# A change to a kernel

A Trainium2 kernel in raw Bass. Each change is traced through the code before it is run; then its result is given, and at the end why.

## The inputs

From the reference program:

~~~python
kernel_name = 'mk_decoder_preln_d2_seqx_r4_d5b6ad'
~~~

The reference program's inputs, by name, type and shape:

~~~text
x: float32 [4, 512, 256]
ctx_512: float32 [4, 1024, 128]
L0_attn_Wq: float32 [256, 256]
L0_attn_bq: float32 [256]
L0_attn_Wk: float32 [256, 256]
L0_attn_bk: float32 [256]
L0_attn_Wv: float32 [256, 256]
L0_attn_bv: float32 [256]
L0_xattn_Wk: float32 [256, 256]
L0_xattn_bk: float32 [256]
L0_xattn_Wq: float32 [256, 256]
L0_xattn_bq: float32 [256]
L0_xattn_Wv: float32 [256, 256]
L0_xattn_bv: float32 [256]
L0_xattn_Wck: float32 [128, 256]
L0_xattn_bck: float32 [256]
L0_xattn_Wcq: float32 [256, 256]
L0_xattn_bcq: float32 [256]
L0_xattn_Wcv: float32 [128, 256]
L0_xattn_bcv: float32 [256]
L0_xattn_Wp: float32 [256, 256]
L0_xattn_bp: float32 [256]
L0_ffn_weight: float32 [256, 256]
L0_ffn_bias: float32 [256]
L1_attn_W_qkv: float32 [256, 768]
L1_attn_b_qkv: float32 [768]
L1_attn_W_out: float32 [256, 256]
L1_attn_b_out: float32 [256]
L1_attn_w_sur: float32 [256]
L1_attn_b_sur: float32 []
L1_attn_threshold: float32 []
L1_xattn_ln1_g: float32 [256]
L1_xattn_ln1_b: float32 [256]
L1_xattn_ln2_g: float32 [256]
L1_xattn_ln2_b: float32 [256]
L1_xattn_a1_wq: float32 [16, 256, 32]
L1_xattn_a1_wk: float32 [16, 256, 32]
L1_xattn_a1_wv: float32 [16, 256, 32]
L1_xattn_a1_li1_w: float32 [512, 256]
L1_xattn_a1_li1_b: float32 [256]
L1_xattn_a1_lnx_g: float32 [256]
L1_xattn_a1_lnx_b: float32 [256]
L1_xattn_a1_lny_g: float32 [256]
L1_xattn_a1_lny_b: float32 [256]
L1_xattn_a1_ln3_g: float32 [256]
L1_xattn_a1_ln3_b: float32 [256]
L1_xattn_a1_li2_w: float32 [256, 1024]
L1_xattn_a1_li2_b: float32 [1024]
L1_xattn_a1_li3_w: float32 [1024, 256]
L1_xattn_a1_li3_b: float32 [256]
L1_xattn_a2_wq: float32 [16, 256, 32]
L1_xattn_a2_wk: float32 [16, 128, 32]
L1_xattn_a2_wv: float32 [16, 128, 32]
L1_xattn_a2_li1_w: float32 [512, 256]
L1_xattn_a2_li1_b: float32 [256]
L1_xattn_a2_lnx_g: float32 [256]
L1_xattn_a2_lnx_b: float32 [256]
L1_xattn_a2_lny_g: float32 [128]
L1_xattn_a2_lny_b: float32 [128]
L1_xattn_a2_ln3_g: float32 [256]
L1_xattn_a2_ln3_b: float32 [256]
L1_xattn_a2_li2_w: float32 [256, 1024]
L1_xattn_a2_li2_b: float32 [1024]
L1_xattn_a2_li3_w: float32 [1024, 256]
L1_xattn_a2_li3_b: float32 [256]
L1_ffn_Wg: float32 [256, 8]
L1_ffn_bg: float32 [8]
L1_ffn_W1: float32 [8, 256, 1024]
L1_ffn_b1: float32 [8, 1024]
L1_ffn_W2: float32 [8, 1024, 256]
L1_ffn_b2: float32 [8, 256]
~~~

## The kernel

This version passes the check below. Parts that the changes do not touch are left out, as marked.

~~~python
from contextlib import ExitStack, contextmanager
import concourse.bass as bass
from concourse import mybir
F32 = mybir.dt.float32
BF16 = mybir.dt.bfloat16
U32 = mybir.dt.uint32
ALU = mybir.AluOpType
ACT = mybir.ActivationFunctionType
AX = mybir.AxisListType
P = 128
B, T, C = 4, 512, 256
TC, CC = 1024, 128
QT, KT, CT = T // P, C // P, TC // P
H, J = 16, 4
HG, W = H // J, 32
D16 = C // H
BANK = 512
EPS = 1e-5
# ... lines 19 to 22 left out
GRID_MAX = 7.5
MAGIC = 12582912.0
def build(nc, dram, out):
    ctx = ExitStack()
    with ctx:
        ctx.enter_context(nc.allow_non_contiguous_dma(reason="bias vectors to columns, once"))
        psum = ctx.enter_context(nc.psum_tensor("psum", [P, 8, BANK], F32))
        x5 = nc.dram_tensor("x_after_layers", [B, P, QT, C], F32, kind="Internal").ap()
        ident = ctx.enter_context(nc.sbuf_tensor("ident", [P, P], F32))
        nhalf = ctx.enter_context(nc.sbuf_tensor("nhalf", [P, QT * QT], F32))
# ... lines 33 to 40 left out
def stage(nc, tag, *names):
    with ExitStack() as s:
        sems = [s.enter_context(nc.semaphore(f"{tag}_{n}")) for n in names]
        with nc.Block() as block:
            yield (block, *sems)
        nums = sorted(x.num for x in sems)
        while nums:
# ... lines 48 to 59 stand in the diff
    def on_vector(dve, then, i=0, src=src, row=None):
        if row is not None:
            row(0)
        for t in range(n):
            if row is not None and t + 1 < n:
                row(t + 1)
            if row is not None:
# ... lines 67 to 72 left out
        dve.tensor_scalar(eps_var[:, 0:n], mv[:, 0:n, 1], EPS, None, ALU.add).then_inc(var_ready, 1)
        dve.wait_ge(rstd_ready, i + 1)
    def on_pool(pool, i=0):
        pool.wait_ge(var_ready, i + 1)
        pool.tensor_tensor(rstd[:, 0:n], eps_var[:, 0:n], nhalf[:, 0:n], ALU.pow).then_inc(rstd_ready, 1)
    return on_vector, on_pool
def decoder_layers(nc, es, dram, x5, psum, ident, nhalf, b1c):
    def sb(name, shape, dt=F32):
        return es.enter_context(nc.sbuf_tensor(name, shape, dt))
# ... lines 82 to 91 left out
    wBp = sb("wBp", [P, HG, C])
    colB, colQK = sb("colB", [P, 2, HG]), sb("colQK", [P, 4, HG])
    wC = sb("wC", [P, KT, C])
# ... lines 95 to 102 left out
    R = {n: rows[:, i, :] for i, n in enumerate(
# ... lines 104 to 121 left out
    x, xa, xo = (sb(n, [P, QT, C]) for n in ("x", "xa", "xo"))
    x_pair, c_all = sb("x_pair", [P, 4, T]), sb("c_pair", [P, 2 * TC + 8])
    c_pair = c_all[:, 0:2 * TC].rearrange("p (a n) -> p a n", a=2)
    xh = x_pair[:, 0:2, :].rearrange("p a (b n) -> p (a b) n", n=C)
    xT = x_pair[:, 2:4, :]
    cT, cnT = c_pair[:, 0:1, :], c_pair[:, 1:2, :]
    yT = sb("yT", [P, HG, T])
    stack = sb("stack", [P, 16384], BF16)
    vbig_all, prob_all = sb("vbig", [P, CT * H * W + 8]), sb("prob", [P, 8 * T + 16])
    vbig = vbig_all[:, 0:CT * H * W]
# ... lines 132 to 136 left out
    stats, mv = sb("stats", [P, CT, 6]), sb("mv", [P, CT, 2])
    eps_var, rstd = sb("eps_var", [P, CT]), sb("rstd", [P, CT])
    small, inverse = sb("small", [P, 32]), sb("inverse", [P, QT * J])
    yT2 = yT[:, KT:2 * KT, :]
    work = stack[:, :].bitcast(F32)
    hT = work[:, 0:FT * T].rearrange("p (f n) -> p f n", f=FT)
    V = vbig[:, 0:QT * H * W].rearrange("p (k n) -> p k n", k=QT)
# ... lines 144 to 150 left out
    def load_qkv(eng, i):
# ... lines 152 to 156 left out
        for w, n in ((w1q, "wq"), (w1k, "wk"), (w1v, "wv")) if i == 1 else ((w2q, "wq"),):
            s = dram[f"L1_xattn_a{i}_{n}"].rearrange("h (k p) d -> k p h d", p=P)
            for k in range(w.shape[1]):
                eng.dma_start(w[:, k, :].rearrange("p (h d) -> p h d", d=W), s[k]).then_inc(slot_loaded[i], 16)
# ... lines 161 to 166 left out
    def load_context(eng, which):
        eng.dma_start(context[:, :, :], dram["ctx_512"][which].rearrange("o (t p) c -> p (o t) c", p=P)).then_inc(rows_in, 16)
    def load_x(eng, which):
        eng.dma_start(x[:, :, :], dram["x"][which].rearrange("o (t p) c -> p (o t) c", p=P)).then_inc(rows_in, 16)
    def load_rows(eng, which):
        load_x(eng, which)
# ... lines 173 to 201 stand in the diff
    vectors, expert_biases = yT[0:n_cols, 0, 0:P], yT[0:NE * FT, 1, 0:P]
    unpadded = [work[:, 1024 + i * KT * C:1024 + (i + 1) * KT * C].rearrange("p (k n) -> p k n", k=KT) for i in range(4)]
    n_late = [0]
    with stage(nc, "start", "blanked", "cleared", "shaped", "zeroed", "linear_in", "small_in", "small_turned", "columns",
               "raw_in", "bias_in", "dc", "quant", "turned") as (
            block, blanked, cleared, shaped, zeroed, linear_in, small_in, small_turned, columns,
            raw_in, bias_in, dc, quant, turned):
# ... lines 209 to 213 left out
        def _(sp):
            def late(dst, src):
                sp.dma_start(dst, src).then_inc(loads, 16)
                n_late[0] += 1
            sp.dma_start(xa[:, 0:KT, :], dram["L0_ffn_weight"].rearrange("(k p) n -> p k n", p=P)).then_inc(linear_in, 16)
# ... lines 219 to 287 left out
        def _(dve):
            then = chained(dve, dc)
            dve.memset(columns_in, 0.0).then_inc(blanked, 1)
            dve.memset(ident[:, :], 1.0).then_inc(cleared, 1)
            dve.memset(avg[:, :], float(H) / 128.0).then_inc(cleared, 1)
            dve.memset(prob[:, 2, 0, 0:P], FAR).then_inc(cleared, 1)
            dve.memset(prob[:, 2, 1, 0:P], -BIG).then_inc(cleared, 1)
            dve.memset(ones_f[:, :], 1.0)
            dve.memset(minus_one[:, :], -1.0)
# ... lines 297 to 305 stand in the diff
            dve.tensor_copy(identb[:, :], ident[:, :])
            dve.tensor_copy(hide_below[:, :], prob[:, 2, 0, 0:P])
            dve.tensor_copy(hide_above[:, :], prob[:, 2, 1, 0:P])
# ... lines 309 to 312 left out
            dve.tensor_tensor(colB[:, 0, :], colB[:, 0, :], colB[:, 1, :], ALU.add)
        @block.tensor
        def _(pe):
# ... lines 316 to 318 left out
            pe.transpose(psum[:, KT + 1, 0:NE * FT], expert_biases, ident[0:NE * FT, 0:NE * FT]).then_inc(small_turned, 1)
            pe.wait_ge(quant, 1)
# ... lines 321 to 324 left out
    def keep_running(pe, times, bank, at=3 * P):
        for _ in range(times):
            pe.matmul(psum[:, bank, at:at + P], ident[:, :], ident[:, :], start=True, stop=True, skip_group_check=True)
    def norm(tag, src, dst=None, turns=(), gain=None, n=QT, width=C, also=None, first=None, more=(), idle=(0, 0),
             beside=None):
        kts = width // P
        passes = [(src, dst, gain)] + list(more)
        jobs, before, loading = first or ((), None, None)
        names = ("dc", "var_ready", "rstd_ready", "normed", "turned", "raw_turned", "summed", "made",
                 "prepared", "pc", "beside_summed")
        with stage(nc, tag, *names) as (block, dc, var_ready, rstd_ready, normed, turned, raw_turned,
# ... lines 336 to 340 left out
                def _(sp):
                    loading(sp)
            @block.gpsimd
            def _(pool):
                if before is not None:
                    before(pool, chained(pool, pc))
                    pool.sem_inc(prepared, 1)
                for i in range(len(passes)):
                    on_pool(pool, i)
            @block.vector
            def _(dve):
# ... lines 352 to 361 left out
                for i, (src_, dst_, gain_) in enumerate(passes):
# ... lines 363 to 367 left out
                    for t in range(n):
                        ins = dve.tensor_scalar(dst_[:, t, :], src_[:, t, :], mv[:, t, 0:1], rstd[:, t:t + 1],
# ... lines 370 to 428 left out
    def products(tag, jobs, before=None, start_wait=None, storing=None):
# ... lines 430 to 454 left out
            def _(act):
                evacuate(act, "act")
            @block.vector
            def _(dve):
                if before is not None:
                    dve.wait_ge(prepared, 1)
                evacuate(dve, "dve")
            @block.gpsimd
            def _(pool):
                if before is not None:
                    before(pool, chained(pool, pc))
                    pool.sem_inc(prepared, 1)
            if storing is not None:
                @block.sync
                def _(sp):
                    for t in range(QT):
                        sp.wait_ge(dve_free, t + 1)
                        storing(sp, t).then_inc(stored, 16)
                    sp.wait_ge(stored, 16 * QT)
    ROWS = 96
    def into_rows(dst, resid, lhs, w, n=C):
        jobs = []
        for t in range(QT):
            pairs = [(lhs[:, k, t * P:(t + 1) * P], w[:, k, :]) for k in range(w.shape[1])]
            def f(eng, bank, t=t):
                return eng.tensor_tensor(dst[:, t, :], bank, resid[:, t, :], ALU.add)
            jobs.append(("dve", pairs, n, f))
        return jobs
    def add_rows(dst, *parts):
        def before(pool, then):
            for part in parts:
                for t in range(QT):
                    p_ = part[:, t, :] if len(part.shape) == 3 else part
                    ins = pool.tensor_tensor(dst[:, t, :], dst[:, t, :], p_, ALU.add)
                then(ins)
        return before
# ... lines 491 to 505 left out
    def whole_heads(tag, q, k, v, V, n_keys, QTg, KTg, MQ, MK, anti=False, wait=None, loading=None, terms=None):
        (wq, srcQ), (wk, srcK), wv = q, k, v
        kts, halves, scale = n_keys // P, n_keys // BANK, W ** -0.5
# ... lines 509 to 516 left out
        first = of_group(0)
# ... lines 518 to 524 left out
        BEHIND = 4
# ... lines 526 to 553 left out
        before = list(range(n_before))
# ... lines 555 to 577 left out
        with stage(nc, tag, "projected", "taken", "split_by_pool", "stored", "placed_a", "placed_b", "measured", "freed",
# ... lines 579 to 768 left out
            def _(dve):
# ... lines 770 to 805 left out
                for n, (g, kt) in enumerate(steps):
# ... lines 807 to 809 left out
                    if g and s < 4:
# ... lines 811 to 814 left out
                        then(dve.reciprocal(rs[:, part], rs[:, part]))
                        if s == 3:
                            dve.tensor_tensor(yT[:, g - 1, :], ob[:, :], rs[:, :], ALU.mult).then_inc(divided, 1)
                    if s == kts - 1 and g + 1 < HG:
                        dve.wait_ge(weighed, n + 1)
# ... lines 820 to 826 stand in the diff
        units = [(t, j, h) for t in range(QT) for j in range(J) for h in range(halves)]
        NU, nm = len(units), QT * J
        def of_group(g):
# ... lines 830 to 832 left out
        first, twos = of_group(0), kts // 2
        jobs = first + of_group(1) + of_tiles(0, twos // 2) + of_group(2) + of_group(3) + of_tiles(twos // 2, twos)
        if ready:
            first = [("q", 0, 0)]
# ... lines 837 to 839 left out
        BEHIND = 4
        quads = [(t, h) for t in range(QT) for h in range(halves)]
        events = [("quad", 0, u) for u in range(len(quads))]
        for g in range(1, HG):
            mine = [("one", g, u) for u in range(NU)]
            behind = BEHIND if g > 1 else 0
# ... lines 846 to 872 left out
        before = list(range(n_before))
# ... lines 874 to 898 left out
        with stage(nc, tag, "projected", "taken", "split_by_pool", "stored", "placed_a", "placed_b", "measured", "freed",
# ... lines 900 to 923 left out
            def _(pe):
# ... lines 925 to 945 left out
                def event(i):
# ... lines 947 to 956 left out
                    if kind == "quad":
# ... lines 958 to 964 left out
                        for j in range(J):
                            r = W * j
                            last = pe.matmul(psum[:, b0 + j, 0:n], QTg[r:r + W, g, t * P:(t + 1) * P],
                                             KTg[r:r + W, g, h * BANK:h * BANK + n], start=not causal, stop=True,
                                             skip_group_check=True)
# ... lines 970 to 977 left out
                    pe.matmul(ring(i)[:, 0:n], MQ[0:ROWS, g % 2, j, t * P:(t + 1) * P],
                              MK[0:ROWS, g % 2, j, h * BANK:h * BANK + n], start=not causal, stop=True,
                              skip_group_check=True).then_inc(measured, 1)
# ... lines 981 to 1023 left out
                pe.wait_ge(taken, len(jobs))
# ... lines 1025 to 1027 left out
                for n, (g, kt) in enumerate(steps):
                    if n + 1 < len(steps):
                        score(n + 1)
                    if kt == 1 and g:
# ... lines 1032 to 1045 stand in the diff
            def _(act):
                act.preload_act_table_set("natural_log_exp_and_others")
                def keys_to_high(g):
                    if g >= 3:
                        act.wait_ge(stored, 64 * (g - 2))
                    for h in range(halves):
                        act.copy(high("k", g, h), whole("k", g, h)).then_inc(keys_high, 1)
                for i, (kind, g, h) in enumerate(jobs):
                    act.wait_ge(projected, i + 1)
                    bank = bank_of(i)
                    if kind == "v":
# ... lines 1057 to 1059 left out
                        last.then_inc(taken, 1)
# ... lines 1061 to 1065 left out
                    if g == 0:
                        act.activation(whole(kind, g, h), bank, ACT.Identity, bias=bias).then_inc(taken, 1)
# ... lines 1068 to 1071 left out
                    act.activation(high(kind, g, h), bank, ACT.Identity, bias=bias).then_inc(taken, 1)
                    if ready and g == 1:
                        keys_to_high(1)
                for n, (g, kt) in enumerate(steps):
                    q0 = first_query(kt)
                    for p in range(2):
# ... lines 1078 to 1081 left out
                        act.activation(prob[:, i % 4, :, q0:T], psum[:, 2 * p:2 * p + 2, q0:T], ACT.Exp,
                                       scale=scale).then_inc(exped, 1)
            @block.gpsimd
            def _(pool):
                pool.memset(pad[:, :, :], 0.0).then_inc(pads_zero, 1)
                for kind, g, h in splits:
                    if ready and kind == "k":
                        pool.wait_ge(keys_high, (g - 1) * halves + h + 1)
                    else:
# ... lines 1091 to 1096 stand in the diff
                            i = 2 * n + p
                            pool.wait_ge(exped, i + 1)
                            d = prob[:, i % 4, :, kt * P:(kt + 1) * P]
                            pool.affine_select(d, d, [[0, 2], [1, P]], ALU.is_ge, 0.0, base=0,
                                               channel_multiplier=-1).then_inc(masked, 1)
            @block.vector
            def _(dve):
                then = chained(dve, dc)
                def event(i):
                    kind, g, u = events[i]
                    dve.wait_ge(measured, i + 1)
                    if kind == "turn":
                        dve.tensor_tensor(QTg[:, g, :], QTg[:, g, :], ring(i), ALU.add).then_inc(freed, 1)
                        return
                    if kind == "quad":
# ... lines 1112 to 1114 left out
                        dve.tensor_reduce(found[:, c:c + J], psum[:, b0:b0 + 4, 0:keys_of(t)], AX.X, ALU.max).then_inc(freed, 1)
# ... lines 1116 to 1130 left out
                dve.memset(V[:, :, :].rearrange("p t (h w) -> p (t h) w", w=W)[:, :, D16:W], 1.0).then_inc(pads_one, 1)
                for ev in before + early:
                    event(ev)
                for n, (g, kt) in enumerate(steps):
# ... lines 1135 to 1138 left out
                    if kt == 3 and g:
                        divide(dve, then, g - 1, spread_in, divided, 0, add)
                    for ev in during[n][1]:
                        event(ev)
                    if kt == kts - 1:
                        dve.wait_ge(weighed, n + 1)
# ... lines 1145 to 1150 stand in the diff
                             start=True, stop=True, skip_group_check=True)
        last.then_inc(gathered, 1)
    def invert(dve, g, gathered, inverted):
        dve.wait_ge(gathered, g + 1)
        dve.reciprocal(inverse[:, :], psum[:, 6 + g % 2, 0:QT * J]).then_inc(inverted, 1)
        dve.wait_ge(inverted, 2 * g + 1)
        dve.tensor_copy(rs.rearrange("p (m w) -> p m w", w=W),
                        inverse[:, :].unsqueeze(2).to_broadcast([P, QT * J, W])).then_inc(inverted, 1)
# ... lines 1159 to 1164 left out
    def divide(dve, then, g, spread_in, divided, g0=0, add=None):
        bank = psum[:, 6 + g % 2, :]
        dve.wait_ge(spread_in, g + 1)
        if add is None:
            dve.tensor_tensor(yT[:, g0 + g, :], ob[:, :], bank, ALU.mult).then_inc(divided, 1)
        else:
            then(dve.tensor_tensor(ob[:, :], ob[:, :], bank, ALU.mult))
            dve.scalar_tensor_tensor(yT[:, g0 + g, :], ob[:, :], add[:, g0 + g:g0 + g + 1],
                                     yT[:, g0 + g, :], ALU.add, ALU.add).then_inc(divided, 1)
        dve.wait_ge(divided, g + 1)
    e = Shared()
# ... lines 1176 to 1182 stand in the diff
        dram, hT, ident, into_rows, load_qkv
    e.mlp_loaded, e.nc, e.norm, e.ob, e.gather_sums, e.invert, e.spread_inverses, e.divide, e.identb = \
        mlp_loaded, nc, norm, ob, gather_sums, invert, spread_inverses, divide, identb
    e.mv, e.eps_var, e.rstd = mv, eps_var, rstd
# ... lines 1187 to 1190 left out
    e.parts2, e.prob, e.products, e.psum,  e.quantise, e.stats, e.hide_below = \
        parts2, prob, products, psum, quantise, stats, hide_below
    e.q_stack, e.rs, e.rscale, e.scal, e.scale, e.slot_loaded, e.sm, e.small = \
        q_stack, rs, rscale, scal, scale, slot_loaded, sm, small
    e.vbig, e.w1k, e.w1q, e.w1v, e.w2k = \
# ... lines 1196 to 1198 left out
    e.wBp, e.wBq, e.wBv, e.wC, e.wD, e.wDo, e.w_li1 = \
        wBp, wBq, wBv, wC, wD, wDo, w_li1
    e.w_li2, e.w_li3, e.w_sur, e.work, e.x, e.x5, e.xT = \
        w_li2, w_li3, w_sur, work, x, x5, xT
    e.xa, e.xh, e.xo, e.yT, e.yT2 = \
# ... lines 1204 to 1207 left out
    e.x_pair, e.c_all, e.vbig_all, e.prob_all, e.parts_all = x_pair, c_all, vbig_all, prob_all, parts_all
# ... lines 1209 to 1212 left out
        def _(sp):
            sp.wait_ge(slot_loaded[0], 48)
            sp.wait_ge(rows_in, 32)
def batch(e, b):
    nc, dram, psum, R, Ccol, ident = e.nc, e.dram, e.psum, e.R, e.Ccol, e.ident
    x, xh, xa, xo, xT, yT2, yT = e.x, e.xh, e.xa, e.xo, e.xT, e.yT2, e.yT
    one = bass.ds(b, 1)
    following = bass.ds((b + 1) & (B - 1), 1)
# ... lines 1221 to 1227 stand in the diff
    work, stack = e.work, e.stack
    e.whole_heads("e1", (e.w1q, xT), (e.w1k, yT2), e.w1v, e.V, T,
                  work[:, 0:2048].rearrange("p (g n) -> p g n", g=HG), work[:, 2048:4096].rearrange("p (g n) -> p g n", g=HG),
                  stack[:, 8192:12288].rearrange("p (s j n) -> p s j n", s=2, j=J),
                  stack[:, 12288:16384].rearrange("p (s j n) -> p s j n", s=2, j=J),
                  anti=True, wait=(e.slot_loaded[1], 96), loading=lambda sp: e.load_qkv(sp, 2))
    clear(nc, e.slot_loaded[1])
    mlp_unit(e, 1, xa, then_norms=((R["L1_xattn_ln2_g"], R["L1_xattn_ln2_b"]),
# ... lines 1236 to 1243 left out
    mlp_unit(e, 2, xa, storing=lambda sp, t: sp.dma_start(x5[:, t, :], xa[:, t, :]), following=following)
def clear(nc, sem):
    nc.all_engine_barrier(sems_to_clear=range(sem.num, sem.num + 1))
def load_mlp(e, eng, i):
    eng.dma_start(e.w_li2[:, :, :], e.dram[f"L1_xattn_a{i}_li2_w"].rearrange("(k p) n -> p k n", p=P)).then_inc(e.mlp_loaded, 16)
    eng.dma_start(e.w_li3[:, :, :], e.dram[f"L1_xattn_a{i}_li3_w"].rearrange("(k p) n -> p k n", p=P)).then_inc(e.mlp_loaded, 16)
def twice_normed(e, first, gain, turns):
    nc, psum, ident, x, xh, xa = e.nc, e.psum, e.ident, e.x, e.xh, e.xa
    stats, mv, eps_var, rstd = e.stats, e.mv, e.eps_var, e.rstd
    jobs, row, _none = first
    N = 2 * P
    HALVES = ((0, 1), (2, 3))
    with stage(nc, "Do", "prepared", "joined", "added", "dc", "var_ready", "rstd_ready", "normed", "turned") as (
# ... lines 1257 to 1273 left out
        def _(act):
            for h in range(2):
                act.wait_ge(turned, h + 1)
                for target, g, b_ in turns:
                    for k in range(KT):
                        act.activation(target[:, k, h * N:(h + 1) * N], psum[:, h, k * N:(k + 1) * N], ACT.Identity,
                                       bias=b_[:, k:k + 1], scale=g[:, k:k + 1])
        @block.gpsimd
        def _(pool):
            for t in range(QT):
                pool.tensor_tensor(x[:, t, :], x[:, t, :], row, ALU.add).then_inc(prepared, 1)
            for h in range(2):
                s = slice(2 * h, 2 * h + 2)
                for i in range(2):
                    pool.wait_ge(var_ready, 2 * h + i + 1)
                    pool.tensor_tensor(rstd[:, s], eps_var[:, s], e.nhalf[:, 0:2], ALU.pow).then_inc(rstd_ready, 1)
        @block.vector
        def _(dve):
            then = chained(dve, dc)
            def join(t):
                dve.wait_ge(joined, t + 1)
                dve.wait_ge(prepared, t + 1)
                jobs[t][1](dve, psum[:, 4 + t, 0:C]).then_inc(added, 1)
                dve.wait_ge(added, t + 1)
                return dve.bn_stats(stats[:, t, :], x[:, t, :])
            def variance(h, factor, shift):
                for t in HALVES[h]:
                    last = dve.bn_aggr(mv[:, t, :], stats[:, t, :])
                then(last)
                s = slice(2 * h, 2 * h + 2)
                dve.tensor_scalar(eps_var[:, s], mv[:, s, 1], factor, shift, ALU.mult, ALU.add).then_inc(var_ready, 1)
# ... lines 1305 to 1318 left out
            def normalise(h):
                dve.wait_ge(rstd_ready, 2 * h + 2)
                for t in HALVES[h]:
                    dve.tensor_scalar(xh[:, t, :], xa[:, t, :], mv[:, t, 0:1], rstd[:, t:t + 1],
                                      ALU.subtract, ALU.mult).then_inc(normed, 1)
# ... lines 1324 to 1333 left out
def mlp_unit(e, i, target, storing=None, then_norms=None, following=None):
    nc, psum, ident, R, Ccol = e.nc, e.psum, e.ident, e.R, e.Ccol
    a = f"L1_xattn_a{i}_"
    w_li1, xo, xa, xh, xT, hT, yT = e.w_li1[i - 1], e.xo, e.xa, e.xh, e.xT, e.hT, e.yT
    stats, mv, eps_var, rstd = e.stats, e.mv, e.eps_var, e.rstd
    ln3_g, ln3_b, li2_b = Ccol[a + "ln3_g"], Ccol[a + "ln3_b"], Ccol[a + "li2_b"]
    N = 2 * P
    HALVES = ((0, 1), (2, 3))
# ... lines 1342 to 1344 left out
    FALL = (2, 3, 4, 5)
    parts = [xa, R[a + "li3_b"]] + ([e.x] if i == 2 else [])
# ... lines 1347 to 1377 left out
            def join(t):
                for k in range(HG):
                    if k == HG - 1:
                        pe.wait_ge(yT_in, t + 1)
                    last = pe.matmul(psum[:, t, 0:C], yT[:, k, t * P:(t + 1) * P], w_li1[:, k, :],
                                     start=(k == 0), stop=(k == HG - 1))
                last.then_inc(joined, 1)
            def turn(h, round_, bank):
                pe.wait_ge(normed, QT * round_ + 2 * h + 2)
                for k in range(KT):
                    for t in HALVES[h]:
                        c = k * N + t % 2 * P
                        last = pe.transpose(psum[:, bank, c:c + P], xh[:, t, k * P:(k + 1) * P], ident[:, :])
                last.then_inc(turned, 1)
# ... lines 1392 to 1459 left out
            def inverse_root(n, h):
                pool.wait_ge(var_ready, n)
                s = slice(2 * h, 2 * h + 2)
                pool.tensor_tensor(rstd[:, s], eps_var[:, s], e.nhalf[:, 0:2], ALU.pow).then_inc(rstd_ready, 1)
# ... lines 1464 to 1487 left out
            def join(t):
                dve.wait_ge(joined, t + 1)
                dve.wait_ge(prepared, t + 1)
                dve.tensor_tensor(xo[:, t, :], psum[:, t, 0:C], xo[:, t, :], ALU.add).then_inc(added, 1)
                dve.wait_ge(added, t + 1)
                return dve.bn_stats(stats[:, t, :], xo[:, t, :])
            def variance(h):
                for t in HALVES[h]:
                    last = dve.bn_aggr(mv[:, t, :], stats[:, t, :])
                then(last)
                s = slice(2 * h, 2 * h + 2)
                dve.tensor_scalar(eps_var[:, s], mv[:, s, 1], EPS, None, ALU.add).then_inc(var_ready, 1)
            def normalise(n, h, src):
                dve.wait_ge(rstd_ready, n)
                for t in HALVES[h]:
                    dve.tensor_scalar(xh[:, t, :], src[:, t, :], mv[:, t, 0:1], rstd[:, t:t + 1],
                                      ALU.subtract, ALU.mult).then_inc(normed, 1)
# ... lines 1505 to 1544 left out
    nc, psum, ident, x, xh, xT = e.nc, e.psum, e.ident, e.x, e.xh, e.xT
    qkv = e.vbig[:, 0:QT * 3 * C].rearrange("p (t n) -> p t n", t=QT)
    context, cn, cT, cnT = e.context, e.normed_context, e.cT, e.cnT
    N = 2 * P
    HALVES = ((0, 1), (2, 3))
    stats = e.scr[:, 0:6 * QT].rearrange("p (t s) -> p t s", s=6)
    mv = e.scr[:, 32:32 + 2 * QT].rearrange("p (t s) -> p t s", s=2)
    eps_var, rstd = e.scr[:, 48:48 + QT], e.scr[:, 64:64 + QT]
    parts = [(t, n0, n) for t in range(QT) for n0, n in ((0, 2 * C), (2 * C, C))]
# ... lines 1554 to 1586 left out
        def _(act):
            act.wait_ge(raw_turned, 1)
            act.copy(cT.rearrange("p k (a n) -> p (k a) n", n=BANK), psum[:, 6:8, :]).then_inc(raw_in, 1)
            for h in range(2):
                act.wait_ge(turned, h + 1)
                act.copy(xT[:, :, h * N:(h + 1) * N], psum[:, h, :].rearrange("p (k n) -> p k n", k=KT)).then_inc(xT_in, 1)
            act.wait_ge(cn_turned, 1)
            act.activation(cnT.rearrange("p k (a n) -> p (k a) n", n=BANK), psum[:, 6:8, :], ACT.Identity,
                           bias=affine[1][:, 0:1], scale=affine[0][:, 0:1])
        @block.gpsimd
        def _(pool):
            for h in range(2):
                s = slice(2 * h, 2 * h + 2)
                pool.wait_ge(var_ready, h + 1)
                pool.tensor_tensor(rstd[:, s], eps_var[:, s], e.nhalf[:, 0:2], ALU.pow).then_inc(rstd_ready, 1)
            pool.wait_ge(var_ready, 3)
            pool.tensor_tensor(e.rstd[:, 0:CT], e.eps_var[:, 0:CT], e.nhalf[:, 0:CT], ALU.pow).then_inc(rstd_ready, 1)
# ... lines 1604 to 1615 left out
            def normalise(h):
                dve.wait_ge(rstd_ready, h + 1)
                for t in HALVES[h]:
                    dve.tensor_scalar(xh[:, t, :], x[:, t, :], mv[:, t, 0:1], rstd[:, t:t + 1],
                                      ALU.subtract, ALU.mult).then_inc(normed, 1)
# ... lines 1621 to 1647 left out
def landmark_attention(e):
    nc, psum, x, ident = e.nc, e.psum, e.x, e.ident
# ... lines 1650 to 1662 left out
    HALVES = ((0, 1), (2, 3))
# ... lines 1664 to 1669 left out
    with stage(nc, "Asm", "keyed", "keys_by_act", "keys_by_dve", "maxed", "exped", "dc", "soft", "turned", "copied", "lm", "lm_in", "k2",
# ... lines 1671 to 1675 left out
        def _(sp):
            sp.wait_ge(e.loads, 16 * e.n_late)
            e.load_kv(sp)
        @block.vector
        def _(dve):
# ... lines 1681 to 1696 left out
            for t in range(QT):
                ins = dve.tensor_tensor(k3[:, t, :], half(t, 1), half(t, 2), ALU.mult)
# ... lines 1699 to 1774 left out
def standard_attention(e):
    x, xT, V, Vc = e.x, e.xT, e.V, e.Vc
    work, stack, colQK, psum = e.work, e.stack, e.colQK, e.psum
    ready = 2
    def late_values(pe, summed):
        for a in range(ready):
            for i in range(2):
                last = pe.matmul(psum[:, 4 + a, i * C:(i + 1) * C], e.cT[:, 0, (CT - 2 * ready + 2 * a + i) * P:(CT - 2 * ready + 2 * a + i + 1) * P],
                                 e.wBcv[:, 0, :], start=True, stop=True)
            last.then_inc(summed, 1)
    def take_late_values(act, summed):
        for a in range(ready):
            act.wait_ge(summed, a + 1)
            for i in range(2):
# ... lines 1789 to 1794 stand in the diff
                   stack[:, 12288:16384].rearrange("p (s j n) -> p s j n", s=2, j=J), causal=True)
# ... lines 1796 to 1856 stand in the diff
    raw = e.prob[:, :, :, :].rearrange("p a b n -> p (a b n)")[:, 0:QT * 2 * C].rearrange("p (t n) -> p t n", t=QT)
    rawv = raw.rearrange("p t (i h d) -> p t i h d", i=2, d=D16)
    square = [xo[:, 2 * i:2 * i + 2, :].rearrange("p a n -> p (a n)") for i in range(2)] + \
        [e.cT[:, 0, i * 2 * C:(i + 1) * 2 * C] for i in range(2)]
    imp, spike = e.small[:, 0:4], e.small[:, 4:8]
    nmin, root, small_c, small_s, big_c, big_s = (e.vbig[:, VW + i * NV:VW + (i + 1) * NV] for i in range(6))
# ... lines 1863 to 1968 left out
        def _(sp):
            e.load_qkv(sp, 1)
# ... lines 1971 to 2181 left out
    jobs = []
    for t in range(QT):
        pairs = [(e.yT[:, g, t * P:(t + 1) * P], e.wDo[:, g, :]) for g in range(HG)]
        def f(eng, bank, t=t):
# ... lines 2186 to 2188 left out
NTL, TL = B * T * 2 // 256 + NE - 1, 256
def mixture(nc, es, dram, x5, out, psum, ident, nhalf, b1c):
    def sb(name, shape, dt=F32):
        return es.enter_context(nc.sbuf_tensor(name, shape, dt))
    NT = B * QT
# ... lines 2194 to 2214 left out
    count_u, counted = sb("count_u", [P, 24], U32), sb("counted", [P, 24])
# ... lines 2216 to 2219 left out
    stats, mv = sb("mstats", [P, NT, 6]), sb("mmv", [P, NT, 2])
    eps_var, rstd = sb("mev", [P, NT]), sb("mrstd", [P, NT])
# ... lines 2222 to 2236 left out
        def _(sp):
            for b in range(B):
                sp.dma_start(xs[:, b * QT:(b + 1) * QT, :], x5[b]).then_inc(batch_in[b], 16)
            sp.dma_start(wg[:, :, :], dram["L1_ffn_Wg"].rearrange("(k p) n -> p k n", p=P)).then_inc(in_, 16)
            sp.dma_start(bg[:, :], dram["L1_ffn_bg"].partition_broadcast(P)).then_inc(in_, 16)
            sp.dma_start(b2s[:, :], dram["L1_ffn_b2"]).then_inc(in_, 16)
            sp.wait_ge(in_, 16 * 3)
# ... lines 2244 to 2276 left out
            def normalise(b):
                dve.wait_ge(rstd_ready, b + 1)
                for t in range(b * QT, (b + 1) * QT):
                    dve.tensor_scalar(xn[0][:, t, 0:C], xs[:, t, :], mv[:, t, 0:1], rstd[:, t:t + 1],
                                      ALU.subtract, ALU.mult).then_inc(normed, 1)
# ... lines 2282 to 2398 left out
        def _(act):
            act.wait_ge(ready, 1)
            act.activation(ex[:, :, :], lg[:, :, :], ACT.Exp).then_inc(exped, 1)
            for i in range(4):
                act.wait_ge(turned, i + 1)
                act.copy(combT[:, i * T:(i + 1) * T], psum[0:NE, i, :]).then_inc(exped, 1)
# ... lines 2405 to 2423 left out
        def _(pool):
            pool.wait_ge(placed, 1)
            pool.wait_ge(cleared, n_cleared)
            for t in range(NT):
                for i in range(2):
                    pool.indirect_dma_start(out=x_sorted[:, :], out_offset=bass.IndirectOffsetOnAxis(
                        ap=pos[:, i, t:t + 1], axis=0), in_=xn[i][:, t, :], in_offset=None).then_inc(sent, 16)
# ... lines 2431 to 2470 left out
        def _(pool):
            for t in range(NTL):
                for a in range(halves):
                    pool.wait_ge(yready, halves * t + a + 1)
                    pool.indirect_dma_start(out=y_rows[:, :], out_offset=bass.IndirectOffsetOnAxis(
                        ap=xg[:, t % XS, a, C + 1:C + 2].bitcast(U32), axis=0), in_=yg[:, t % 2, a, :],
                        in_offset=None).then_inc(y_out[t % 2], 16)
# ... lines 2478 to 2558 left out
def kernel(**inputs):
# ... lines 2560 to 2564 left out
    for name, a in inputs.items():
# ... lines 2566 to 2569 left out
        dram[name] = nc.dram_tensor(f"in_{name}", a.shape, mybir.dt.from_np(a.dtype), kind="ExternalInput").ap()
# ... lines 2571 to 2574 left out
~~~

## The check

Each version is built for the chip and then run in the instruction-level simulator with its race detector on. The run must end, and the outputs must be finite and agree with the reference within bounds. A version can fail by a data race, a semaphore race, a deadlock, NaN or inf, wrong values, a read of memory that it has not written, or a refusal by the build. The simulator fills memory that was never written with NaN and refuses most reads of bytes that still belong to an earlier tile.

## Change 1, to the kernel above

~~~diff
--- before.py
+++ after.py
@@ -48,12 +48,13 @@
             n = next((i for i, v in enumerate(nums) if v != nums[0] + i), len(nums))
             nc.all_engine_barrier(sems_to_clear=range(nums[0], nums[0] + n))
             nums = nums[n:]
-def chained(eng, sem):
-    count = [0]
+def chained(eng, sem, behind=0, count=None):
+    count = [0] if count is None else count
     def then(ins):
         count[0] += 1
         ins.then_inc(sem, 1)
-        eng.wait_ge(sem, count[0])
+        if count[0] > behind:
+            eng.wait_ge(sem, count[0] - behind)
     return then
 def norm_stats(nc, tag, src, stats, mv, rstd, eps_var, nhalf, n, sems):
     chain, var_ready, rstd_ready = sems
@@ -173,29 +174,44 @@
         load_context(eng, which)
     def spread(v):
         return v.partition_broadcast(P)
-    def quantise(dve, then, src, n, a, b_, c_, amax, scale, rscale):
-        nb = n * C // 32
-        s3 = src.rearrange("p t (b e) -> p (t b) e", e=32)
-        a3 = a.rearrange("p t (b e) -> p (t b) e", e=32)
-        wide3 = [P, nb, 32]
-        then(dve.tensor_reduce(amax, s3, AX.X, ALU.max, apply_absolute_value=True))
-        then(dve.tensor_scalar(scale, amax, 1.0 / GRID_MAX, 1e-30, ALU.mult, ALU.max))
-        then(dve.reciprocal(rscale, scale))
-        then(dve.tensor_tensor(a3, s3, rscale.unsqueeze(2).to_broadcast(wide3), ALU.mult))
-        then(dve.tensor_tensor(b_, a, a, ALU.mult))
-        dve.tensor_scalar(c_, b_, 4.0, -4.0, ALU.is_ge, ALU.mult)
-        then(dve.tensor_scalar(src, b_, 16.0, -2.0, ALU.is_ge, ALU.mult))
-        then(dve.scalar_tensor_tensor(b_, c_, 8.0, src, ALU.add, ALU.add))
-        then(dve.tensor_scalar(c_, c_, -1.0 / 32.0, 0.125, ALU.mult, ALU.add))
-        then(dve.scalar_tensor_tensor(c_, src, -0.125, c_, ALU.mult, ALU.add))
-        then(dve.tensor_tensor(a, a, b_, ALU.mult))
-        then(dve.tensor_scalar(src, a, MAGIC, None, ALU.add))
-        then(dve.tensor_scalar(src, src, MAGIC, None, ALU.subtract))
-        then(dve.tensor_tensor(b_, src, a, ALU.subtract))
-        then(dve.tensor_scalar(b_, b_, 0.5, None, ALU.is_ge))
-        then(dve.tensor_tensor(src, src, b_, ALU.subtract))
-        then(dve.tensor_tensor(src, src, c_, ALU.mult))
-        then(dve.tensor_tensor(s3, s3, scale.unsqueeze(2).to_broadcast(wide3), ALU.mult))
+    def quantise(dve, then, settled, parts, done):
+        def blocks(v):
+            return v.rearrange("p t (b e) -> p (t b) e", e=32)
+        def per_block(v, n):
+            return v.unsqueeze(2).to_broadcast([P, n * C // 32, 32])
+        for src, n, a, b_, c_, amax, scale, rscale in parts:
+            then(dve.tensor_reduce(amax, blocks(src), AX.X, ALU.max, apply_absolute_value=True))
+        for src, n, a, b_, c_, amax, scale, rscale in parts:
+            then(dve.tensor_scalar(scale, amax, 1.0 / GRID_MAX, 1e-30, ALU.mult, ALU.max))
+        for src, n, a, b_, c_, amax, scale, rscale in parts:
+            then(dve.reciprocal(rscale, scale))
+        for src, n, a, b_, c_, amax, scale, rscale in parts:
+            then(dve.tensor_tensor(blocks(a), blocks(src), per_block(rscale, n), ALU.mult))
+        for src, n, a, b_, c_, amax, scale, rscale in parts:
+            then(dve.tensor_tensor(b_, a, a, ALU.mult))
+        for src, n, a, b_, c_, amax, scale, rscale in parts:
+            then(dve.tensor_scalar(c_, b_, 4.0, -4.0, ALU.is_ge, ALU.mult))
+        for src, n, a, b_, c_, amax, scale, rscale in parts:
+            then(dve.tensor_scalar(src, b_, 16.0, -2.0, ALU.is_ge, ALU.mult))
+        for src, n, a, b_, c_, amax, scale, rscale in parts:
+            then(dve.scalar_tensor_tensor(b_, c_, 8.0, src, ALU.add, ALU.add))
+        for src, n, a, b_, c_, amax, scale, rscale in parts:
+            then(dve.tensor_scalar(c_, c_, 1.0 / 32.0, -0.125, ALU.mult, ALU.add))
+        for src, n, a, b_, c_, amax, scale, rscale in parts:
+            then(dve.scalar_tensor_tensor(c_, src, 0.125, c_, ALU.mult, ALU.add))
+        for src, n, a, b_, c_, amax, scale, rscale in parts:
+            then(dve.tensor_tensor(a, a, b_, ALU.mult))
+        for src, n, a, b_, c_, amax, scale, rscale in parts:
+            then(dve.tensor_scalar(src, a, MAGIC, None, ALU.add))
+        for src, n, a, b_, c_, amax, scale, rscale in parts:
+            then(dve.scalar_tensor_tensor(b_, src, MAGIC, a, ALU.subtract, ALU.subtract))
+        for src, n, a, b_, c_, amax, scale, rscale in parts:
+            then(dve.scalar_tensor_tensor(src, b_, 0.5, src, ALU.is_ge, ALU.subtract))
+        for src, n, a, b_, c_, amax, scale, rscale in parts:
+            then(dve.scalar_tensor_tensor(src, src, MAGIC, c_, ALU.add, ALU.mult))
+        settled()
+        for src, n, a, b_, c_, amax, scale, rscale in parts:
+            dve.tensor_tensor(blocks(src), blocks(src), per_block(scale, n), ALU.mult).then_inc(done, 1)
     amax, scale, rscale = (ob[:, i * 32:(i + 1) * 32] for i in range(3))
     n_rows = n_cols + 6 * HG
     columns_in = yT[0:n_rows, 0, 0:P]
@@ -297,9 +313,9 @@
             dve.memset(ones_b[:, :], 1.0)
             dve.memset(nhalf[:, :], -0.5)
             dve.wait_ge(linear_in, 16)
-            quantise(dve, then, xa[:, 0:KT, :], KT, xo[:, 0:KT, :], xh[:, 0:KT, :],
-                     work[:, 0:KT * C].rearrange("p (t n) -> p t n", t=KT), amax[:, 0:16], scale[:, 0:16], rscale[:, 0:16])
-            dve.sem_inc(quant, 1)
+            quantise(dve, then, lambda: None, [(xa[:, 0:KT, :], KT, xo[:, 0:KT, :], xh[:, 0:KT, :],
+                                  work[:, 0:KT * C].rearrange("p (t n) -> p t n", t=KT),
+                                  amax[:, 0:16], scale[:, 0:16], rscale[:, 0:16])], quant)
             dve.wait_ge(shaped, 5)
             strips = ident[:, :].rearrange("p (j w) -> p j w", w=W)
             dve.tensor_copy(pads_of[:, :], strips[:, :, D16])
@@ -820,7 +836,8 @@
                         if g:
                             dve.wait_ge(divided, g)
                         dve.tensor_copy(ob[:, :], psum[:, 6, :]).then_inc(values_lifted, 1)
-    def narrow_heads(tag, q, k, v, V, n_keys, QTg, KTg, MQ, MK, causal=False, add=None, ready=0):
+    def narrow_heads(tag, q, k, v, V, n_keys, QTg, KTg, MQ, MK, causal=False, add=None, ready=0,
+                     next_products=(), beside=None):
         (wq, bq, srcQ), (wk, bk, srcK), wv = q, k, v
         kts, halves, scale = n_keys // P, n_keys // BANK, D16 ** -0.5
         steps = [(g, kt) for g in range(HG) for kt in range(kts)]
@@ -1032,14 +1049,25 @@
                         gather(g - 1)
                     for ev in during[n][0]:
                         event(ev)
+                    if g == HG - 1 and kt >= 4:
+                        if kt == 4 and next_products:
+                            pe.wait_ge(divided, HG - 1)
+                        for t, k in next_products[2 * kt - 8:2 * kt - 6]:
+                            join_attention(pe, t, k)
                     weigh(n)
                     if kt == 2 and g:
                         spread_inverses(pe, g - 1, inverted, spread_in)
                     for ev in during[n][1]:
                         event(ev)
-                keep_running(pe, 3, 3)
+                for t, k in next_products[8:10]:
+                    join_attention(pe, t, k)
+                if not next_products:
+                    keep_running(pe, 3, 3)
                 gather(HG - 1)
-                keep_running(pe, 2, 3)
+                for t, k in next_products[10:]:
+                    join_attention(pe, t, k)
+                if not next_products:
+                    keep_running(pe, 2, 3)
                 spread_inverses(pe, HG - 1, inverted, spread_in)
                 keep_running(pe, 6, 3)
             @block.scalar
@@ -1091,6 +1119,8 @@
                         pool.wait_ge(taken, jobs.index((kind, g, h)) + 1)
                     pool.tensor_tensor(middle(kind, g, h), whole(kind, g, h), high(kind, g, h),
                                        ALU.subtract).then_inc(split_by_pool, 1)
+                if beside is not None:
+                    beside(pool)
                 if causal:
                     for n, (g, kt) in enumerate(steps):
                         for p in range(2):
@@ -1145,6 +1175,9 @@
                         dve.tensor_copy(ob[:, :], psum[:, 6 + g % 2, :]).then_inc(lifted, 1)
                 invert(dve, HG - 1, gathered, inverted)
                 divide(dve, then, HG - 1, spread_in, divided, 0, add)
+    def join_attention(pe, t, k):
+        return pe.matmul(psum[:, 4 + t // 2, t % 2 * C:(t % 2 + 1) * C], yT[:, k, t * P:(t + 1) * P], wBp[:, k, :],
+                         start=(t % 2 == 0 and k == 0), stop=(k == HG - 1), skip_group_check=True)
     def gather_sums(pe, g, gathered):
         for t in range(QT):
             last = pe.matmul(psum[:, 6 + g % 2, t * J:(t + 1) * J], ob[:, t * P:(t + 1) * P], pads_of[:, :],
@@ -1176,7 +1209,7 @@
     e.Ccol, e.R, e.ROWS, e.V, e.Vc, e.add_rows, e.amax = \
         Ccol, R, ROWS, V, Vc, add_rows, amax
     e.whole_heads, e.stack, e.colQK, e.nhalf, e.minus_one = whole_heads, stack, colQK, nhalf, minus_one
-    e.keep_running = keep_running
+    e.keep_running, e.join_attention = keep_running, join_attention
     e.narrow_heads, e.avg, e.bA, e.bD, e.cT, e.cnT, e.colB = \
         narrow_heads, avg, bA, bD, cT, cnT, colB
     e.dram, e.hT, e.ident, e.into_rows, e.load_qkv = \
@@ -1221,7 +1254,9 @@
     a2 = "L1_xattn_a2_"
     beginning(e, (Ccol[a2 + "lny_g"], Ccol[a2 + "lny_b"]))
     landmark_attention(e)
-    last_products = hyperbolic_attention(e, fp6_linear(e, standard_attention(e)))
+    standard_attention(e)
+    fp6_linear(e)
+    last_products = hyperbolic_attention(e)
     a1 = "L1_xattn_a1_"
     twice_normed(e, last_products, (R["L1_xattn_ln1_g"], R["L1_xattn_ln1_b"]),
                  [(xT, Ccol[a1 + "lnx_g"], Ccol[a1 + "lnx_b"]), (yT2, Ccol[a1 + "lny_g"], Ccol[a1 + "lny_b"])])
@@ -1789,6 +1824,9 @@
                 act.copy(Vc[:, CT - 2 * ready + 2 * a + i, :].rearrange("p (h w) -> p h w", w=W)[:, :, 0:D16],
                          psum[:, 4 + a, i * C:(i + 1) * C].rearrange("p (h w) -> p h w", w=D16))
     e.norm("n2", x, e.xh, turns=[(xT, None, None)], idle=(8, 5), beside=(late_values, take_late_values))
+    def add_bias(pool):
+        for t in range(QT):
+            pool.tensor_tensor(x[:, t, :], x[:, t, :], e.R["L0_xattn_bp"], ALU.add)
     e.narrow_heads("Ba", (e.wBq, colQK[:, 0, :], xT), (e.wBk, colQK[:, 1, :], xT), e.wBv, V, T,
                    work[:, 0:2048].rearrange("p (g n) -> p g n", g=HG), work[:, 2048:4096].rearrange("p (g n) -> p g n", g=HG),
                    stack[:, 8192:12288].rearrange("p (s j n) -> p s j n", s=2, j=J),
@@ -1796,61 +1834,148 @@
     e.narrow_heads("Bca", (e.wBcq, colQK[:, 2, :], xT), (e.wBck, colQK[:, 3, :], e.cT), e.wBcv, Vc, TC,
                    work[:, 0:2048].rearrange("p (g n) -> p g n", g=HG), e.context_keys,
                    stack[:, 12288:16384].rearrange("p (s j n) -> p s j n", s=2, j=J),
-                   stack[:, 4096:12288].rearrange("p (s j n) -> p s j n", s=2, j=J), add=e.colB[:, 0, :], ready=ready)
-    return e.into_rows(x, x, e.yT, e.wBp), e.add_rows(x, e.R["L0_xattn_bp"]), lambda sp: load_mlp(e, sp, 1)
-def fp6_linear(e, first):
-    nc, psum, x, xh = e.nc, e.psum, e.x, e.xh
-    e.norm("Bo", x, xh, first=first)
-    sc = [e.vbig[:, i * QT * C:(i + 1) * QT * C].rearrange("p (t n) -> p t n", t=QT) for i in range(3)]
+                   stack[:, 4096:12288].rearrange("p (s j n) -> p s j n", s=2, j=J), add=e.colB[:, 0, :], ready=ready,
+                   next_products=[(t, k) for t in range(QT) for k in range(HG - 1)], beside=add_bias)
+def fp6_linear(e):
+    nc, psum, x, xh, xT, ident, R = e.nc, e.psum, e.x, e.xh, e.xT, e.ident, e.R
+    stats, mv, eps_var, rstd = e.stats, e.mv, e.eps_var, e.rstd
+    N = 2 * P
+    HALVES = ((0, 1), (2, 3))
+    scratch = [e.vbig[:, i * QT * C:(i + 1) * QT * C].rearrange("p (t n) -> p t n", t=QT) for i in range(3)]
     keys = e.work[:, 4096:8192].rearrange("p (g n) -> p g n", g=HG)
     values = e.work[:, 0:4096].rearrange("p (t n) -> p t n", t=CT)
     jobs = [("k", g, h) for g in range(HG) for h in range(2)] + [("v", t, 0) for t in range(CT)]
-    with stage(nc, "Cq", "dc", "quant", "turned", "projected", "taken") as (
-            block, dc, quant, turned, projected, taken):
+    nb = N // 16
+    def tiles(v, h):
+        return v[:, 2 * h:2 * h + 2, :]
+    def blocks(v, h):
+        return v[:, h * nb:(h + 1) * nb]
+    def of_half(h):
+        return psum[:, 4 + h, :].rearrange("p (t n) -> p t n", t=2)
+    with stage(nc, "Cq", "joined", "added", "var_ready", "rstd_ready", "dc", "normed", "biased", "quant", "turned", "xT_in", "summed",
+               "projected", "taken", "x_turned") as (
+            block, joined, added, var_ready, rstd_ready, dc, normed, biased, quant, turned, xT_in, summed,
+            projected, taken, x_turned):
         @block.sync
         def _(sp):
+            load_mlp(e, sp, 1)
             sp.wait_ge(taken, 2 * HG)
             sp.dma_start(e.a2_keys, e.work[:, 4096:8192]).then_inc(e.a2_stored, 16)
             sp.wait_ge(taken, len(jobs))
             sp.dma_start(e.a2_values, e.work[:, 0:4096]).then_inc(e.a2_stored, 16)
-        @block.vector
-        def _(dve):
-            then = chained(dve, dc)
-            e.quantise(dve, then, xh[:, :, :], QT, *sc, e.amax, e.scale, e.rscale)
-            dve.sem_inc(quant, 1)
         @block.tensor
         def _(pe):
+            def turn(h, bank):
+                for k in range(KT):
+                    for t in HALVES[h]:
+                        c = k * N + t % 2 * P
+                        last = pe.transpose(psum[:, bank, c:c + P], xh[:, t, k * P:(k + 1) * P], ident[:, :])
+                return last
+            for h in range(2):
+                for t in HALVES[h]:
+                    last = e.join_attention(pe, t, HG - 1)
+                last.then_inc(joined, 1)
             pe.wait_ge(e.kv_loaded, 32)
             for i, (kind, g, h) in enumerate(jobs):
                 if i >= 4:
                     pe.wait_ge(taken, i - 3)
-                bank = psum[:, 2 + i % 4, :]
+                bank = psum[:, i % 4, :]
                 if kind == "k":
                     last = pe.matmul(bank, e.w2k[:, 0, g * P:(g + 1) * P], e.cnT[:, 0, h * BANK:(h + 1) * BANK],
                                      start=True, stop=True)
                 else:
                     last = pe.matmul(bank, e.cnT[:, 0, g * P:(g + 1) * P], e.w2v[:, 0, :], start=True, stop=True)
                 last.then_inc(projected, 1)
-            pe.wait_ge(quant, 1)
-            for t in range(QT):
-                for k in range(KT):
-                    last = pe.transpose(psum[:, k, t * P:(t + 1) * P], xh[:, t, k * P:(k + 1) * P], e.ident[:, :])
-            last.then_inc(turned, 1)
+            pe.wait_ge(taken, len(jobs))
+            e.keep_running(pe, 20, 0)
+            for h in range(2):
+                pe.wait_ge(quant, h + 1)
+                turn(h, 6 + h).then_inc(turned, 1)
+            for h in range(2):
+                pe.wait_ge(xT_in, h + 1)
+                pe.wait_ge(added, h + 1)
+                for t in HALVES[h]:
+                    for k in range(KT):
+                        last = pe.matmul(of_half(h)[:, t % 2, :], xT[:, k, t * P:(t + 1) * P], e.wC[:, k, :],
+                                         start=(t % 2 == 0 and k == 0), stop=(k == KT - 1), skip_group_check=True)
+                last.then_inc(summed, 1)
+            for h in range(2):
+                e.keep_running(pe, (10, 4)[h], 0)
+                pe.wait_ge(normed, 2 * QT - 2 + 2 * h)
+                turn(h, 6 + h).then_inc(x_turned, 1)
+            e.keep_running(pe, 6, 0)
         @block.scalar
         def _(act):
             for i, (kind, g, h) in enumerate(jobs):
                 act.wait_ge(projected, i + 1)
-                bank = psum[:, 2 + i % 4, :]
+                bank = psum[:, i % 4, :]
                 if kind == "v":
                     act.copy(values[:, g, :], bank).then_inc(taken, 1)
                     continue
                 act.copy(keys[:, g, h * BANK:(h + 1) * BANK], bank).then_inc(taken, 1)
-            act.wait_ge(turned, 1)
-            act.copy(e.xT[:, :, :], psum[:, 0:KT, :])
-    return e.into_rows(x, x, e.xT, e.wC), e.add_rows(x, e.R["L0_ffn_bias"]), None
-def hyperbolic_attention(e, first):
+            for h in range(2):
+                act.wait_ge(turned, h + 1)
+                act.copy(xT[:, :, h * N:(h + 1) * N], psum[:, 6 + h, :].rearrange("p (k n) -> p k n", k=KT)).then_inc(xT_in, 1)
+            for h in range(2):
+                act.wait_ge(x_turned, h + 1)
+                act.copy(xT[:, :, h * N:(h + 1) * N], psum[:, 6 + h, :].rearrange("p (k n) -> p k n", k=KT))
+        @block.gpsimd
+        def _(pool):
+            def inverse_root(n, h):
+                pool.wait_ge(var_ready, n)
+                s = slice(2 * h, 2 * h + 2)
+                pool.tensor_tensor(rstd[:, s], eps_var[:, s], e.nhalf[:, 0:2], ALU.pow).then_inc(rstd_ready, 1)
+            inverse_root(1, 0)
+            inverse_root(2, 1)
+            for h in range(2):
+                pool.wait_ge(normed, 2 * h + 2)
+                for t in HALVES[h]:
+                    ins = pool.tensor_tensor(x[:, t, :], x[:, t, :], R["L0_ffn_bias"], ALU.add)
+                ins.then_inc(biased, 1)
+            inverse_root(3, 0)
+            inverse_root(4, 1)
+        @block.vector
+        def _(dve):
+            counted = [0]
+            then = chained(dve, dc, 0, counted)
+            then_other_half = chained(dve, dc, 1, counted)
+            def join(h):
+                dve.tensor_tensor(tiles(x, h), of_half(h), tiles(x, h), ALU.add).then_inc(added, 1)
+            def variance(h, n):
+                dve.wait_ge(added, n)
+                for t in HALVES[h]:
+                    last = dve.bn_stats(stats[:, t, :], x[:, t, :])
+                then(last)
+                for t in HALVES[h]:
+                    last = dve.bn_aggr(mv[:, t, :], stats[:, t, :])
+                then(last)
+                s = slice(2 * h, 2 * h + 2)
+                dve.tensor_scalar(eps_var[:, s], mv[:, s, 1], EPS, None, ALU.add).then_inc(var_ready, 1)
+            def normalise(h, n):
+                dve.wait_ge(rstd_ready, n)
+                for t in HALVES[h]:
+                    dve.tensor_scalar(xh[:, t, :], x[:, t, :], mv[:, t, 0:1], rstd[:, t:t + 1],
+                                      ALU.subtract, ALU.mult).then_inc(normed, 1)
+            for h in range(2):
+                dve.wait_ge(joined, h + 1)
+                join(h)
+            for h in range(2):
+                variance(h, h + 1)
+            for h in range(2):
+                normalise(h, h + 1)
+            dve.wait_ge(normed, QT)
+            e.quantise(dve, then_other_half, lambda: dve.wait_ge(dc, counted[0]),
+                       [(tiles(xh, h), 2) + tuple(tiles(v, h) for v in scratch) +
+                        tuple(blocks(v, h) for v in (e.amax, e.scale, e.rscale)) for h in range(2)], quant)
+            for h in range(2):
+                dve.wait_ge(summed, h + 1)
+                dve.wait_ge(biased, h + 1)
+                join(h)
+                variance(h, h + 3)
+            for h in range(2):
+                normalise(h, h + 3)
+def hyperbolic_attention(e):
     nc, psum, x, V, ident, xo, xT = e.nc, e.psum, e.x, e.V, e.ident, e.xo, e.xT
-    e.norm("Co", x, e.xh, first=first, turns=[(xT, None, None)], idle=(11, 5))
     VW, NV = QT * H * W, QT * 2 * H
     QS, KS = (e.work[:, i * 2048:(i + 1) * 2048].rearrange("p (g n) -> p g n", g=HG) for i in range(2))
     wide = [e.work[:, i * 2048:(i + 1) * 2048].rearrange("p (t h w) -> p t h w", t=QT, h=H) for i in (2, 3)]
~~~

### Trace

1. Hunks in order.
- `chained` gains `behind` and a shareable `count`.
- `quantise` becomes a loop over `parts` with `settled` and `done`, and its constants change sign.
- The start stage passes one part, with `quant` as `done`.
- `narrow_heads` gains `next_products` (PE, banks 4 and 5) and `beside` (Pool).
- `join_attention` is new and reads `yT` and `wBp`.
- `batch` calls `standard_attention`, `fp6_linear` and `hyperbolic_attention` separately.
- `add_bias` adds to `x` in Bca.
- `fp6_linear` absorbs norms Bo and Co in stage Cq, using banks 0 to 7 and new semaphores.

2. Quantise arithmetic: does the sign change alter values? Take a block element with b_ = a² ≥ 16. Then c_ = -4 and src = -2, so b_ = -4 + 8 - 2 = 2, as before. Old c_: 0.125 + 0.125 + 0.25 = 0.5. New c_: -4/32 - 0.125 = -0.25, then -2·0.125 - 0.25 = -0.5. For b_ < 4 the new c_ is -0.125 against 0.125. So c_ is exactly negated. Rounding: src = r + MAGIC, and `scalar_tensor_tensor(b_, src, MAGIC, a, ALU.subtract, ALU.subtract)` gives r - a, as before. Next, (b_ >= 0.5) - src = ind - r - MAGIC; these are integers near 1.5·2^23, exact in fp32. Then (that + MAGIC)·c_ = -(r - ind)·(-c) = (r - ind)·c. The same value results; a zero may carry a minus sign, which is harmless. The order (in0 op0 scalar) op1 in1 matches `divide`, where `add` is the scalar.

3. Does `behind=1` leave a read-after-write open on DVE? The Trainium skill's VectorE page says the DRAIN does not make a same-engine read-after-write safe, so a wait is needed. With two parts, op k goes to part 0 (count c-1) then part 1 (count c); after the latter the wait is dc ≥ c-1, so part 0's op k is complete before its op k+1. After op k+1 of part 0 (count c+1) the wait is dc ≥ c, which covers part 1's op k. VectorE is strict FIFO and every increment on `dc` comes from DVE, so the value c-1 names one instruction. The c_ op formerly lacked a `then` and now has one. Parts use disjoint tiles: xh tiles 0-1 and 2-3, scratch likewise, amax columns 0:16 and 16:32. `settled` waits for the full count before the final multiply.

4. The shared count: `then` and `then_other_half` both take `counted`. The first phase makes 4 `then` calls, each waiting fully. The first quantise reduce makes 5 and waits for 4. The second phase goes on from the same list. Counts agree.

5. Start stage: `then` has behind 0 and `settled` is a no-op. The last multiply is preceded by a full wait and increments `quant` once; the tensor engine waits for 1. Formerly DVE also waited on that multiply. The printed DVE lines after it touch `strips`, `pads_of`, `identb`, masks and `colB`, not `xa` or `scale`. Lines 309 to 312 are left out.

6. Shapes: n = 2 gives 2·256/32 = 16 blocks and `nb = N // 16` = 16. `per_block` gives [P, 16, 32], equal to `blocks(src)`. Scratch takes 3·1024 = 3072 of vbig's 4096 columns. V and Vc are finished with after Bca.

7. `next_products` has 4·3 = 12 entries. At kt = 4, 5, 6, 7 the slices are 0:2, 2:4, 4:6, 6:8; then 8:10 and 10:12. All are issued once. Ba has kts = 4 and an empty tuple, so nothing changes there and the `keep_running` calls remain.

8. Is yT ready? At kt = 4 of g = 3 PE waits `divided` ≥ 3. `divide(..., g - 1, ...)` at kt == 3 of g = 3 is the third increment, attached to the instruction writing `yT[:, 2, :]`. Could this deadlock? That divide needs `spread_in` ≥ 3, which PE issues at kt == 2 of g = 3, earlier in PE's own order. DVE waits on `weighed` only at kt == 7. No cycle. k = 3 is deferred to Cq, after the last divide.

9. Are banks 4 and 5 free? Exp reads banks 0-3 (`2 * p:2 * p + 2`); weighing, gathering and spreading use 6 + g % 2. Events probably use banks 4 and 5 for measuring, but they serve the next group, and g = 3 has none to come. The DVE event reads for group 3 come before divide(2) in DVE order if scheduled in g = 2, and PE has waited on that divide. Lines 846 to 872 are left out, so the schedule itself is unseen.

10. Accumulation bits: t = 0, k = 0 starts and clears bank 4; t = 1, k = 0 has start False and finds its columns' bits clear, so it overwrites, which the PSUM page of the Trainium skill gives as an idiom for disjoint columns. k = 3 in Cq has start False and adds. Does anything clear banks 4 or 5 in between? `keep_running(pe, 6, 3)` touches bank 3; the final gather and spread touch bank 7. The partial sums survive.

11. `add_bias`: Pool adds the bias to x in Bca. No printed line of that stage reads or writes x; norm n2 read it in an earlier stage. DVE's first join is in the next stage, past the barrier. Operands are SBUF, legal for Pool. wBp was read as weights in Bo before; Asm waits for `e.loads` ahead of Ba.

12. Cq first joins: PE increments `joined` after t = 1 and t = 3; DVE waits 1, 2 and reads bank 4 then 5. One PSUM and one SBUF input is legal. PE's projection jobs rotate over banks 0-3, each reuse behind `taken` ≥ i - 3. No overlap with 4 and 5.

13. Norm one: `variance` waits `added` 1, 2; Pool waits `var_ready` 1, 2; DVE waits `rstd_ready` 1, 2; `normed` reaches 4, and DVE waits for QT before reading xh. Pool's bias add waits `normed` 2 then 4, so x is no longer being read by that half; `biased` 1, 2 gates the second join. Closed by `dve.wait_ge(biased, h + 1)`.

14. Middle: `quant` 1, 2 gates the transposes into banks 6, 7; ACT copies to xT and raises `xT_in`. PE then waits `xT_in` and `added` h + 1 before overwriting bank 4 + h, which covers DVE's first read. start is at t even, k = 0, and the odd tile overwrites on clear bits. `summed` 1, 2 gates DVE.

15. Norm two: `added` 3, 4; `var_ready` 3, 4; `rstd_ready` 3, 4; `normed` 6, 8, and PE waits 2·4 - 2 + 2h = 6, 8. Is xh overwritten while PE still transposes? The second normalise follows both `summed` waits, which PE raises after those transposes. Pool overwrites rstd only after `var_ready` 3, later than the first normalise. ACT's second xT write follows `x_turned`, which PE issues after the matmuls that read xT; MATMULs complete in program order. Banks 6 and 7 are reused after both `xT_in` waits.

16. Removed pieces: `load_mlp` moves from Bo to Cq on the sync engine, raising `mlp_loaded` by the same 32. Nothing in Cq reads those weights. The `a2_stored` DMAs read `work` as before; their wait sits in unprinted hyperbolic lines, and Co never touched `work`. `hyperbolic_attention` still finds x, xh and xT filled.

17. Weighing: no fault stands. The riskiest access is the early write to banks 4 and 5 in Bca, closed by `pe.wait_ge(divided, HG - 1)`, with the event schedule unseen; next is the interleaved quantise, closed by `eng.wait_ge(sem, count[0] - behind)`. The forecast is a pass, with a bank race as the leftover risk.

Verdict before the run: it passes the check (chance of passing: 86 in 100).

### Result

The version passed the check. It also gave the right result on a Trainium2 chip.

## Why change 1 passed

A near version failed with a data race:

~~~text
RaceCondition: Single-core race (core 0)
READ(x_pair) without proper synchronization with prior op WRITE(x_pair) which is DVE instruction #386, but this READ is only synchronized with DVE instructions through #385.
Prior Instruction I-3150 : DVE TensorScalarPtr wait:S[Cq_dc]>=32 out=[dt.float32@x_pair_set+512:[[2048, 128], [1, 512]]] in=[dt.float32@x_pair_set+512:[[2048, 128], [1, 512]], 12582912, dt.float32@vbig_set+2560:[[4104, 128], [1, 512]]] op0=AluOpType.add reverse0=False op1=AluOpType.mult reverse1=False apply_transpose=False is_tensor_scalar_addr=False is_scalar_tensor_tensor=True is_tensor_tensor_scan=False negate_second_output=False  update:S[Cq_dc]++1
[cut]
~~~

From that version to this one:

~~~diff
--- before.py
+++ after.py
@@ -175,5 +175,5 @@
     def spread(v):
         return v.partition_broadcast(P)
-    def quantise(dve, then, parts, done):
+    def quantise(dve, then, settled, parts, done):
         def blocks(v):
             return v.rearrange("p t (b e) -> p (t b) e", e=32)
@@ -210,4 +210,5 @@
         for src, n, a, b_, c_, amax, scale, rscale in parts:
             then(dve.scalar_tensor_tensor(src, src, MAGIC, c_, ALU.add, ALU.mult))
+        settled()
         for src, n, a, b_, c_, amax, scale, rscale in parts:
             dve.tensor_tensor(blocks(src), blocks(src), per_block(scale, n), ALU.mult).then_inc(done, 1)
@@ -313,5 +314,5 @@
             dve.memset(nhalf[:, :], -0.5)
             dve.wait_ge(linear_in, 16)
-            quantise(dve, then, [(xa[:, 0:KT, :], KT, xo[:, 0:KT, :], xh[:, 0:KT, :],
+            quantise(dve, then, lambda: None, [(xa[:, 0:KT, :], KT, xo[:, 0:KT, :], xh[:, 0:KT, :],
                                   work[:, 0:KT * C].rearrange("p (t n) -> p t n", t=KT),
                                   amax[:, 0:16], scale[:, 0:16], rscale[:, 0:16])], quant)
@@ -1964,6 +1965,7 @@
                 normalise(h, h + 1)
             dve.wait_ge(normed, QT)
-            e.quantise(dve, then_other_half, [(tiles(xh, h), 2) + tuple(tiles(v, h) for v in scratch) +
-                                                      tuple(blocks(v, h) for v in (e.amax, e.scale, e.rscale)) for h in range(2)], quant)
+            e.quantise(dve, then_other_half, lambda: dve.wait_ge(dc, counted[0]),
+                       [(tiles(xh, h), 2) + tuple(tiles(v, h) for v in scratch) +
+                        tuple(blocks(v, h) for v in (e.amax, e.scale, e.rscale)) for h in range(2)], quant)
             for h in range(2):
                 dve.wait_ge(summed, h + 1)
~~~

The place most easily broken is the end of the two-part `quantise`. `chained(dve, dc, 1, counted)` lets each `then` wait one increment behind. That is enough while two parts on disjoint tiles alternate and every operation is followed by another `then`, because the next one clears the missing increment.

The four `then` calls in `variance` bring `dc` to 4. Fifteen loops over two parts add 30, so the last operation, part 1's `scalar_tensor_tensor(src, src, MAGIC, c_, ALU.add, ALU.mult)`, is increment 34, and the wait after it is for 33 only. The final multiplies increment `done` and never call `then`, so without `settled()` nothing waits for 34 before part 1's final multiply reads that output; the next `then`, in the second `variance`, comes too late.

`lambda: dve.wait_ge(dc, counted[0])` supplies that wait for 34 before both multiplies. The near version lacked `settled()`. Its message names the write at `x_pair_set+512` (tiles 2-3 of `xh`) issued under `wait:S[Cq_dc]>=32`, which is what the preceding `then` (33 less 1) gives, and a read synchronised only through #385 against write #386. The reader is cut off; it is likely part 1's final multiply.

The deciding rule is the race detector's, as its message shows: the read must be synchronized with the prior write, #386; a skill page says that VectorE's DRAIN does not make a same-engine read-after-write safe. The near version on the chip: not run.

The trace in hindsight. The forecast was right. Step 3 decided it: "`settled` waits for the full count before the final multiply". It named the line but did not count to 34, nor show that without it part 1's product would be read after a wait for 33. Step 17 credits the interleaved quantise to `eng.wait_ge(sem, count[0] - behind)` alone, which leaves out the last multiply; step 3 had it.

Step 9 rested on left-out event lines ("Events probably use banks 4 and 5"); step 11 on unprinted loads of `wBp`; step 16 on unprinted waits in `hyperbolic_attention`. The pass settles these for the simulator, and the correct chip result agrees.

To carry over. Where a chain of VectorE operations waits one increment behind, count the last increment and check that whatever reads its output outside the chain waits for the full count.
